# A change to a kernel

A Trainium2 kernel in raw Bass. Each change is traced through the code before it is run; then its result is given, and at the end why.

## The inputs

From the reference program:

~~~python
kernel_name = 'mk_gnn_ffn_d2_gnn_r32_d09f75'
~~~

The reference program's inputs, by name, type and shape:

~~~text
x: float32 [3125, 256]
src: int32 [50000]
dst: int32 [50000]
edge_weight: float32 [50000]
L0_gnn_W1: float32 [256, 256]
L0_gnn_W2: float32 [256, 256]
L0_ffn_gate_w: float32 [256, 8]
L0_ffn_gate_b: float32 [8]
L0_ffn_w1: float32 [8, 256, 1024]
L0_ffn_b1: float32 [8, 1024]
L0_ffn_w2: float32 [8, 1024, 256]
L0_ffn_b2: float32 [8, 256]
L1_gnn_W1: float32 [256, 256]
L1_gnn_a1_src: float32 [4, 64]
L1_gnn_a1_dst: float32 [4, 64]
L1_gnn_b1: float32 [256]
L1_gnn_ln_g: float32 [256]
L1_gnn_ln_b: float32 [256]
L1_gnn_W2: float32 [256, 256]
L1_gnn_a2_src: float32 [1, 256]
L1_gnn_a2_dst: float32 [1, 256]
L1_gnn_b2: float32 [256]
L1_ffn_W_gat: float32 [256, 16]
L1_ffn_att_src: float32 [4, 4]
L1_ffn_att_dst: float32 [4, 4]
L1_ffn_b_gat: float32 [16]
L1_ffn_ln_gamma: float32 [16]
L1_ffn_ln_beta: float32 [16]
L1_ffn_W1: float32 [4, 256, 512]
L1_ffn_b1: float32 [4, 512]
L1_ffn_W2: float32 [4, 512, 256]
L1_ffn_b2: float32 [4, 256]
L1_ffn_edge_index: int32 [2, 32768]
~~~

## The kernel

This version passes the check below. Parts that the changes do not touch are left out, as marked.

~~~python
from contextlib import ExitStack
import concourse.bass as bass
from concourse import mybir
P = 128
D = 256
N = 3125
T = 25
NP_ = T * P
TAIL = N - (T - 1) * P
U = 5
TURNS = T // U
E0 = 50000
B = 7
NBLK = 56
EPAD = NBLK * B * P
# ... lines 16 to 20 left out
VIS = NBLK * T + 4
TURNS2 = NBLK * T // 2 + 1
# ... lines 23 to 31 left out
CAP = 489
# ... lines 33 to 98 left out
    m.ps = ctx.enter_context(nc.psum_tensor("ps", [P, 8, 512], F32))
def alloc_edges(nc, ctx, m):
# ... lines 101 to 103 left out
    m.src = sb("src_t", [P, NBLK, B], U32)
    m.dw = sb("dw_t", [P, NBLK, 2, B])
    m.tiles = sb("tiles", [1, TURNS2], I32)
    m.blocks = sb("blocks", [1, TURNS2], I32)
    m.cum = sb("cum", [1, LEAD + NBLK], I32)
# ... lines 109 to 115 left out
def project(nc, m, name, kind, w, cols, heads=0, table=None, first=None, gat=0, bias=None, scales=(), puts=None, on_act=0, fetch=None):
# ... lines 117 to 121 left out
    with Phase(nc, name) as f:
# ... lines 123 to 162 left out
        with nc.Block() as block:
# ... lines 164 to 185 left out
            def _(v):
                step = Steps(v, s_f)
                def before(i):
# ... lines 189 to 195 left out
                    if first == "attention":
# ... lines 197 to 202 left out
                        v.sem_inc(s_div, 1)
# ... lines 204 to 357 left out
def visit_turn(nc, eng, m, i):
    tiles = eng.value_load(m.tiles[0:1, ds(i, 1)], min_val=0, max_val=(1 << 25) - 1)
    blocks = eng.value_load(m.blocks[0:1, ds(i, 1)], min_val=0, max_val=(1 << 24) - 1)
    def part(packed, k, bits, top):
        return nc.s_assert_within(eng.snap(packed // (1 << bits * k) % (1 << bits)), 0, top,
                                  skip_runtime_bounds_check_because="packed from smaller values")
    return [part(tiles, k, 5, NONE) for k in range(5)], [part(blocks, k, 6, NBLK - 1) for k in range(4)]
def visit_turns(eng, m):
    total = eng.value_load(m.cum[0:1, LEAD + NBLK - 1:LEAD + NBLK], min_val=NBLK, max_val=NBLK * T)
    return eng.snap((total + 1) // 2)
def blocks_done(sp, m, s_used, ahead, s_free, k):
    visits = sp.value_load(m.cum[0:1, LEAD + k:LEAD + k + 1], min_val=1, max_val=NBLK * T)
    sp.wait_ge(s_used, visits + ahead)
    sp.sem_inc(s_free, 1)
def follow(sp, m, s_rows, s_ready, s_used, ahead, s_free, rows=None, s_rowsin=None, s_dready=None):
    def load(b):
        sp.dma_start(rows[:, b % DEPTH, :], m.drows[b:b + 1, :].rearrange("o n -> (o n)").partition_broadcast(P)).then_inc(s_rowsin[b % DEPTH], 16)
    def loaded(b):
        sp.wait_ge(s_rowsin[b % DEPTH], 16 * (b // DEPTH + 1))
        sp.sem_inc(s_dready, 1)
# ... lines 378 to 382 left out
    for b in range(NBLK):
        sp.wait_ge(s_rows[b % DEPTH], 16 * B * (b // DEPTH + 1))
        sp.sem_inc(s_ready, 1)
        if b >= SLACK and b - SLACK + DEPTH < NBLK:
            blocks_done(sp, m, s_used, ahead, s_free, b - SLACK)
        if rows is not None:
            if b + DEPTH - SLACK < NBLK:
                load(b + DEPTH - SLACK)
            if b + 2 < NBLK:
                loaded(b + 2)
def gather_rows(pool, m, G, table, s_rows, s_free, loops=None):
    for b in range(NBLK):
# ... lines 395 to 403 left out
class Opening:
    def __init__(self, nc, f, m, A, S, hot, table):
        self.m, self.A, self.table = m, A, table
        XN = m.XN[:].rearrange("p t c -> p (t c)")
        self.raw = XN[0:NBLK, 0:2 * ROWE].bitcast(I32).rearrange("p (k e) -> p k e", k=2)
        self.rawf = XN[0:NBLK, 2 * ROWE:5 * ROWE].rearrange("p (k e) -> p k e", k=3)
        self.inb = XN[0:NBLK, 5 * ROWE:5 * ROWE + VIS]
        room = f.sb("inb2", [P, VIS])
        self.inb2 = room[0:NBLK, :]
# ... lines 413 to 415 left out
        self.bi = f.sb("bi", [NBLK, 2], I32)
        self.bf = f.sb("bf", [NBLK, 2])
        self.cnt = f.sb("cnt", [NBLK, 4])
        self.fifth = f.sb("fifth", [1, TURNS2], I32)
        self.half = f.sb("half", [1, 2, TURNS2])
        self.rows16 = f.sb("rows16", [NBLK, ROWE], U16)
# ... lines 422 to 428 left out
        self.s_w = f.sem("p_w")
# ... lines 430 to 451 left out
    def sync(self, sp, m):
# ... lines 453 to 465 left out
        for k, (name, n) in enumerate((("L0_gnn_W1", "c1"), ("L0_gnn_W2", "c2"), ("L1_gnn_W1", "g1"), ("L1_gnn_W2", "g2"),
                                       ("L0_ffn_gate_w", "gate"), ("L1_ffn_W_gat", "gat"))):
            wide = {"gate": NEXP, "gat": 16}[n] if n in ("gate", "gat") else D
            sp.dma_start(m.W[n][:, :, 0:wide], A[name].rearrange("(k p) n -> p k n", p=P)).then_inc(self.s_w, 16)
# ... lines 470 to 473 left out
        sp.wait_ge(self.s_w, 6 * 16)
# ... lines 475 to 503 left out
    def vector(self, v, m):
# ... lines 505 to 519 left out
        v.sem_inc(self.s_row, 1)
# ... lines 521 to 538 left out
        def column(k):
            out = (m.src[:], m.dw[:, :, 0, :], m.dw[:, :, 1, :])[k]
            v.wait_ge(self.s_tr, k + 1)
            v.tensor_copy(out.rearrange("p b j -> p j b"),
                          m.ps[:, (0, 5, 6)[k], 0:B * NBLK].rearrange("p (j b) -> p j b", j=B)).then_inc(self.s_cp, 1)
# ... lines 544 to 562 left out
        v.sem_inc(self.s_base, 1)
        v.wait_ge(self.s_sum, 1)
        step(v.tensor_copy(cnt[:, 1:2], m.ps[0:NBLK, 1, 0:1]))
        v.sem_inc(self.s_base, 1)
        step(v.tensor_tensor(cnt[:, 2:3], cnt[:, 1:2], cnt[:, 0:1], ALU.subtract))
        step(v.tensor_tensor(cnt[:, 3:4], bf[:, 0:1], cnt[:, 2:3], ALU.subtract))
        io = m.iota[0:NBLK, 0:VIS]
        step(v.tensor_scalar(inb2, io, cnt[:, 1:2], None, ALU.is_lt))
        step(v.scalar_tensor_tensor(out=inb, in0=io, scalar=cnt[:, 2:3], in1=inb2, op0=ALU.is_ge, op1=ALU.mult))
        v.sem_inc(self.s_base, 1)
        v.wait_ge(self.s_sum, 2)
        step(v.memset(m.cum[:], 0))
        v.sem_inc(self.s_vis, 1)
        step(v.tensor_copy(m.cum[:, LEAD:LEAD + NBLK], m.ps[0:1, 1, 0:NBLK]))
        for k in range(3):
            v.wait_ge(self.s_sum, 3 + k)
            step(v.tensor_copy(seq[k][:, 1:VIS + 1].rearrange("p (a c) -> p a c", a=3), m.ps[0:1, 2 + 3 * (k % 2):5 + 3 * (k % 2), 0:VIS // 3]))
            v.sem_inc(self.s_vis, 1)
# ... lines 581 to 584 left out
        step(v.scalar_tensor_tensor(out=bl, in0=bl, scalar=-float(NBLK - 1), in1=on, op0=ALU.add, op1=ALU.mult))
        step(v.tensor_scalar(bl, bl, float(NBLK - 1), None, ALU.add))
# ... lines 587 to 600 left out
        v.sem_inc(self.s_tables, 1)
        v.wait_ge(self.s_tab, 16 * TURNS)
    def tensor(self, pe, m):
        cnt = self.cnt
        pe.wait_ge(self.s_row, 1)
        for k in range(3):
            for j in range(B):
                last = pe.transpose(m.ps[:, (0, 5, 6)[k], j * NBLK:(j + 1) * NBLK], self.rawf[:, k, j * P:(j + 1) * P],
                                    m.ident[0:NBLK, 0:NBLK])
            last.then_inc(self.s_tr, 1)
        pe.wait_ge(self.s_base, 1)
        pe.matmul(m.ps[0:NBLK, 1, 0:1], m.upper[0:NBLK, 0:NBLK], cnt[:, 0:1], start=True, stop=True).then_inc(self.s_sum, 1)
        pe.wait_ge(self.s_base, 2)
        pe.transpose(m.ps[0:1, 1, 0:NBLK], cnt[:, 1:2], m.ident[0:NBLK, 0:NBLK]).then_inc(self.s_sum, 1)
        pe.wait_ge(self.s_base, 3)
        pe.wait_ge(self.s_cp, 3)
        for k, col in enumerate((cnt[:, 3:4], m.pcol[0:NBLK, 0:1], m.ones[0:NBLK, 0:1])):
            pe.wait_ge(self.s_vis, max(k, 1))
            for a in range(3):
                last = pe.matmul(m.ps[0:1, 2 + 3 * (k % 2) + a, 0:VIS // 3], col, self.inb[:, a * (VIS // 3):(a + 1) * (VIS // 3)],
                                 start=True, stop=True)
            last.then_inc(self.s_sum, 1)
        pe.wait_ge(self.s_tables, 1)
        pe.wait_ge(self.s_w, 6 * 16)
        for k in range(2):
            for b in range(2):
                last = pe.transpose(m.ps[:, 3, k * D + b * P:k * D + b * P + P], m.W["c1"][:, b, k * P:(k + 1) * P], m.ident[:])
        last.then_inc(self.s_wt, 1)
        pe.wait_ge(self.s_wc, 1)
        for b in range(2):
            for k in range(2):
                last = pe.matmul(m.ps[:, 4, b * D:(b + 1) * D], self.turned[:, k, b * P:(b + 1) * P], m.W["c2"][:, k, :],
                                 start=(k == 0), stop=(k == 1))
        last.then_inc(self.s_wm, 1)
# ... lines 635 to 695 left out
class CountEdges:
# ... lines 697 to 713 left out
    def vector(self, v, m):
# ... lines 715 to 727 left out
        v.sem_inc(self.s_cnt, 1)
# ... lines 729 to 820 left out
def convolve(nc, m, name, table, extra, into, fresh):
    with Phase(nc, name) as f:
        G = f.sb("G", [P, DEPTH, B, D])
        dw = f.sb("dw", [P, 2, 2, B])
        S = f.sb("S", [P, 2, B, P])
# ... lines 826 to 830 left out
        s_S = f.sem("S")
        s_mm = f.sem("mm")
        s_add = f.sem("add")
        beside = extra(f, S)
        with nc.Block() as block:
# ... lines 836 to 852 left out
            def _(v):
# ... lines 854 to 858 left out
                v.sem_inc(s_add, 1)
                def place(n, p, t, b):
                    if n is not p:
                        v.wait_ge(s_mm, n)
                        v.wait_ge(s_S, n - 1)
                    v.tensor_copy(dw[:, p, :, :], m.dw[:, ds(b, 1), :, :].rearrange("p o a j -> p (o a) j")).then_inc(s_dw, 1)
                    v.wait_ge(s_dw, n + 1)
                    for j in range(B):
                        ins = v.tensor_scalar(S[:, p, j, :], m.iota[:, ds(P * t, P)], dw[:, p, 0, j:j + 1],
                                              dw[:, p, 1, j:j + 1], ALU.is_equal, ALU.mult)
                    ins.then_inc(s_S, 1)
                def add(n, p, t):
                    v.wait_ge(s_mm, n + 2)
                    v.wait_ge(s_add, n + 1)
                    v.tensor_tensor(into[:, ds(t, 1), 0:D], into[:, ds(t, 1), 0:D],
                                    m.ps[:, p:p + 1, 0:D], ALU.add).then_inc(s_add, 1)
                t, b = visit_turn(nc, v, m, 0)
                place(0, 0, t[1], b[0])
                place(1, 1, t[2], b[1])
                add(0, 0, t[1])
                turns = visit_turns(v, m)
                with v.Fori(1, turns) as i:
                    t, b = visit_turn(nc, v, m, i)
                    place(2 * i, 0, t[1], b[0])
                    add(2 * i - 1, 1, t[0])
                    place(2 * i + 1, 1, t[2], b[1])
                    add(2 * i, 0, t[1])
                t, b = visit_turn(nc, v, m, turns)
                add(2 * turns - 1, 1, t[0])
            @block.tensor
            def _(pe):
                for x in beside:
                    x.tensor(pe, m)
                pe.sem_inc(s_mm, 1)
                turns = visit_turns(pe, m)
                with pe.Fori(0, turns) as i:
                    t, b = visit_turn(nc, pe, m, i)
                    for p in range(2):
                        n = 2 * i + p
                        pe.wait_ge(s_ready, b[p] + 1)
                        pe.wait_ge(s_S, n + 1)
                        for j in range(B):
                            ins = pe.matmul(m.ps[:, p, 0:D], S[:, p, j, :], G[:, ds(b[p] % DEPTH, 1), j, :],
                                            start=(j == 0), stop=(j == B - 1))
                        ins.then_inc(s_mm, 1)
def convolve_weighted(nc, m, name, table, w, extra, into):
    with Phase(nc, name) as f:
        G = f.sb("G", [P, DEPTH, B, D])
        dw = f.sb("dw", [P, 2, 2, B])
        S = f.sb("S", [P, 2, B, P])
        sums = f.sb("sums", [P, 2, D])
        turned = f.sb("turned", [P, 2, 2, P])
        s_tab = f.sem("tab")
        s_rows = [f.sem(f"rows{q}") for q in range(DEPTH)]
        s_ready = f.sem("ready")
        s_free = f.sem("free")
        s_dw = f.sem("dw")
        s_S = f.sem("S")
        s_mm = f.sem("mm")
        s_sums = f.sem("sums")
        s_tr = f.sem("tr")
        s_turned = f.sem("turned")
        s_w = f.sem("w")
        s_add = f.sem("add")
        beside = extra(f)
        with nc.Block() as block:
            @block.sync
            def _(sp):
                for i in range(TURNS):
                    sp.dma_start(table.rearrange("(t p) c -> p t c", p=P)[:, U * i:U * i + U, :],
                                 m.ACC[:, U * i:U * i + U, 0:D]).then_inc(s_tab, 16)
                sp.wait_ge(s_tab, 16 * TURNS)
                follow(sp, m, s_rows, s_ready, s_mm, 1, s_free)
            @block.gpsimd
            def _(pool):
                pool.wait_ge(s_tab, 16 * TURNS)
                gather_rows(pool, m, G, table, s_rows, s_free)
            @block.scalar
            def _(act):
                for x in beside:
                    x.load(act, m)
                def out_of_bank(n, p):
                    act.wait_ge(s_mm, n + 2)
                    act.copy(sums[:, p, :], m.ps[:, p, 0:D]).then_inc(s_sums, 1)
                def turn(n, p):
                    act.wait_ge(s_tr, n + 1)
                    act.copy(turned[:, p, :, :], m.ps[:, 2 + p, 0:2 * P].rearrange("p (k n) -> p k n", k=2)).then_inc(s_turned, 1)
                out_of_bank(0, 0)
                turn(0, 0)
                out_of_bank(1, 1)
                turn(1, 1)
                out_of_bank(2, 0)
                turn(2, 0)
                out_of_bank(3, 1)
                turns = visit_turns(act, m)
                with act.Fori(2, turns) as i:
                    turn(2 * i - 1, 1)
                    out_of_bank(2 * i, 0)
                    turn(2 * i, 0)
                    out_of_bank(2 * i + 1, 1)
                turn(2 * turns - 1, 1)
            @block.vector
            def _(v):
                for x in beside:
                    x.vector(v, m)
                v.sem_inc(s_add, 1)
                def place(n, p, t, b):
                    if n is not p:
                        v.wait_ge(s_mm, n)
                        v.wait_ge(s_S, n - 1)
                    v.tensor_copy(dw[:, p, :, :], m.dw[:, ds(b, 1), :, :].rearrange("p o a j -> p (o a) j")).then_inc(s_dw, 1)
                    v.wait_ge(s_dw, n + 1)
                    for j in range(B):
                        ins = v.tensor_scalar(S[:, p, j, :], m.iota[:, ds(P * t, P)], dw[:, p, 0, j:j + 1],
                                              dw[:, p, 1, j:j + 1], ALU.is_equal, ALU.mult)
                    ins.then_inc(s_S, 1)
                def add(n, p, t):
                    v.wait_ge(s_w, n + 1)
# ... lines 977 to 993 stand in the diff
            def _(pe):
                pe.sem_inc(s_mm, 1)
                def sum_up(n, p, b):
                    pe.wait_ge(s_ready, b + 1)
                    pe.wait_ge(s_S, n + 1)
                    for j in range(B):
                        ins = pe.matmul(m.ps[:, p, 0:D], S[:, p, j, :], G[:, ds(b % DEPTH, 1), j, :],
                                        start=(j == 0), stop=(j == B - 1))
                    ins.then_inc(s_mm, 1)
                def weigh(n, p):
                    pe.wait_ge(s_sums, n + 1)
                    for k in range(2):
                        ins = pe.transpose(m.ps[:, 2 + p, k * P:(k + 1) * P], sums[:, p, k * P:(k + 1) * P], m.ident[:])
                    ins.then_inc(s_tr, 1)
                    pe.wait_ge(s_turned, n + 1)
                    for k in range(2):
                        ins = pe.matmul(m.ps[:, 4 + p, 0:D], turned[:, p, k, :], w[:, k, :], start=(k == 0), stop=(k == 1))
                    ins.then_inc(s_w, 1)
                t, b = visit_turn(nc, pe, m, 0)
                sum_up(0, 0, b[0])
                sum_up(1, 1, b[1])
                weigh(0, 0)
                t, b = visit_turn(nc, pe, m, 1)
                sum_up(2, 0, b[0])
                weigh(1, 1)
                sum_up(3, 1, b[1])
                weigh(2, 0)
                turns = visit_turns(pe, m)
                with pe.Fori(2, turns) as i:
                    t, b = visit_turn(nc, pe, m, i)
                    sum_up(2 * i, 0, b[0])
                    weigh(2 * i - 1, 1)
                    sum_up(2 * i + 1, 1, b[1])
                    weigh(2 * i, 0)
                weigh(2 * turns - 1, 1)
class SelfLoops:
    def __init__(self, f, m, hc, H, loops, at):
        self.hc, self.H, self.loops, self.at = hc, H, loops, at
        self.es = f.sb("les", [P, T, H])
        self.top = f.sb("ltop", [P, H])
        self.tops = f.sb("ltops", [P, H])
        self.sc = f.sb("lsc", [P, -(-loops // P), H])
        self.left = f.sb("lleft", [P, T, 2 * H])
        self.s_v = f.sem("lv")
        self.s_top = f.sem("ltop")
        self.s_tops = f.sem("ltops")
        self.s_sc = f.sem("lsc")
        self.s_w = f.sem("lw")
        self.flat = f.sb("lflat", [H, 1])
        self.diag = f.sb("ldiag", [H, H])
        self.s_turn = f.sem("lturn")
        self.s_diag = f.sem("ldiag")
        self.s_wide = f.sem("lwide")
    def tensor(self, pe, m):
        if self.H == 1:
            return
        H = self.H
        pe.wait_ge(self.s_top, 1)
        pe.transpose(m.ps[0:H, 6, 0:P], self.top[:], m.ident[:]).then_inc(self.s_turn, 1)
        pe.wait_ge(self.s_diag, 1)
        pe.matmul(m.ps[:, 7, 0:H], m.ones[0:H, :], self.diag[:], start=True, stop=True).then_inc(self.s_wide, 1)
    def gpsimd(self, pool):
        if self.H > 1:
            return
        pool.wait_ge(self.s_top, 1)
        pool.partition_all_reduce(self.tops[:], self.top[:], P, bass.bass_isa.ReduceOp.max).then_inc(self.s_tops, 1)
    def scalar(self, act, m):
        act.wait_ge(self.s_sc, 1)
        act.activation(m.ACC[:, 0:-(-self.loops // P), self.hc:self.hc + self.H], self.sc[:], ACT.Exp).then_inc(self.s_w, 1)
    def vector(self, v, m):
        hc, H, at, es, sc, left = self.hc, self.H, self.at, self.es, self.sc, self.left
        ed = m.EDU[:, :, 0:H]
        bound = m.EDU[:, :, H:2 * H]
        step = Steps(v, self.s_v)
        step(v.tensor_copy(es[:], m.ACC[:, :, at:at + H]))
        step(v.tensor_scalar(es[:, T - 1, :], es[:, T - 1, :], m.pen[:, 0:1], None, ALU.add))
        v.tensor_reduce(self.top[:], es[:].rearrange("p t h -> p h t"), X_, ALU.max).then_inc(self.s_top, 1)
        if H > 1:
            v.wait_ge(self.s_turn, 1)
            step(v.tensor_reduce(self.flat[:], m.ps[0:H, 6, 0:P], X_, ALU.max))
            step(v.tensor_scalar(self.diag[:], m.ident[0:H, 0:H], self.flat[:, 0:1], None, ALU.mult))
            v.sem_inc(self.s_diag, 1)
            v.wait_ge(self.s_wide, 1)
            step(v.tensor_copy(self.tops[:], m.ps[:, 7, 0:H]))
        else:
            v.wait_ge(self.s_tops, 1)
        big = self.tops[:].rearrange("p (o h) -> p o h", o=1).broadcast_to([P, T, H])
        step(v.tensor_tensor(bound, ed, big, ALU.add))
        step(v.scalar_tensor_tensor(out=bound, in0=bound, scalar=SLOPE, in1=bound, op0=ALU.mult, op1=ALU.max))
        own = -(-self.loops // P)
        step(v.tensor_tensor(sc[:], m.ACC[:, 0:own, at:at + H], ed[:, 0:own, :], ALU.add))
        step(v.scalar_tensor_tensor(out=sc[:], in0=sc[:], scalar=SLOPE, in1=sc[:], op0=ALU.mult, op1=ALU.max))
        step(v.tensor_tensor(sc[:], sc[:], bound[:, 0:own, :], ALU.subtract))
        step(v.tensor_scalar(sc[:], sc[:], 0.0, None, ALU.min))
        step(v.tensor_scalar(sc[:, own - 1, :], sc[:, own - 1, :], m.own[:, 0:1], None, ALU.add))
        v.sem_inc(self.s_sc, 1)
        step(v.memset(m.ACC[:, own:T, 0:hc + H], 0.0))
        rest = m.EDU[:, :, 0:2 * H]
# ... lines 1092 to 1097 left out
        v.wait_ge(self.s_w, 1)
# ... lines 1099 to 1103 left out
def attend(nc, m, name, H, table, late):
    one = H == 1
    W = D + H
# ... lines 1107 to 1109 left out
    with Phase(nc, name) as f:
# ... lines 1111 to 1115 left out
        S = f.sb("S", [P, 2, B, P])
# ... lines 1117 to 1136 left out
        s_w = f.sem("w")
        s_dw = f.sem("dw")
        s_S = f.sem("S")
        s_msg = f.sem("msg")
        s_mm = f.sem("mm")
        s_add = f.sem("add")
        with nc.Block() as block:
# ... lines 1144 to 1152 left out
            def _(act):
                loops.scalar(act, m)
                turns = visit_turns(act, m)
                with act.Fori(0, turns) as i:
                    if not one:
                        _, blk = visit_turn(nc, act, m, i)
                    for p in range(2):
# ... lines 1160 to 1162 left out
                        if one:
                            act.activation(wt[:, p, :, :], z[:, p, :, :], ACT.Exp).then_inc(s_w, 1)
# ... lines 1165 to 1174 left out
                        ins.then_inc(s_w, 1)
            @block.vector
            def _(v):
# ... lines 1178 to 1186 left out
                v.sem_inc(s_add, 1)
# ... lines 1188 to 1213 left out
                def visit(n, p, t, b, b_next, t_after, b_after, t_last):
                    dst = m.dw[:, ds(b, 1), 0:1, :].rearrange("p o a j -> p (o a j)")
                    if one:
# ... lines 1217 to 1225 left out
                        v.wait_ge(s_w, n + 1)
# ... lines 1227 to 1253 left out
                def add(n, p, t):
                    v.wait_ge(s_mm, n + 3)
                    v.wait_ge(s_add, n + 1)
                    v.tensor_tensor(m.ACCX[:, ds(t, 1), 0:W], m.ACCX[:, ds(t, 1), 0:W],
                                    m.ps[:, p:p + 1, 0:W], ALU.add).then_inc(s_add, 1)
                t, b = visit_turn(nc, v, m, 0)
# ... lines 1260 to 1267 left out
                visit(0, 0, t[1], b[0], b[1], t[3], b[2], None)
                visit(1, 1, t[2], b[1], b[2], t[4], b[3], t[1])
                turns = visit_turns(v, m)
                with v.Fori(1, turns) as i:
                    t, b = visit_turn(nc, v, m, i)
                    visit(2 * i, 0, t[1], b[0], b[1], t[3], b[2], t[0])
                    visit(2 * i + 1, 1, t[2], b[1], b[2], t[4], b[3], t[1])
                t, b = visit_turn(nc, v, m, turns)
                add(2 * turns - 1, 1, t[0])
            @block.tensor
            def _(pe):
                loops.tensor(pe, m)
                pe.sem_inc(s_mm, 2)
# ... lines 1281 to 1288 left out
                def sums(n, p, b):
                    pe.wait_ge(s_S, n + 1)
                    if not one:
                        pe.wait_ge(s_msg, n + 1)
                        pe.wait_ge(s_w, n + 1)
                    if n is not p:
                        pe.wait_ge(s_add, n)
# ... lines 1296 to 1300 left out
                t, b = visit_turn(nc, pe, m, 0)
# ... lines 1302 to 1307 left out
                turns = visit_turns(pe, m)
                with pe.Fori(1, turns) as i:
                    t, b = visit_turn(nc, pe, m, i)
# ... lines 1311 to 1319 left out
def routing(nc, m, A, w, b2, b1r, b1):
# ... lines 1321 to 1324 left out
    with Phase(nc, "rt") as f:
# ... lines 1326 to 1370 left out
        with nc.Block() as block:
# ... lines 1372 to 1460 left out
            def _(v):
# ... lines 1462 to 1482 left out
                def place(g):
                    a, b = GROUPS[g]
                    n = b - a
                    eb = [P, NEXP, n]
                    oh = ohs[g][:].rearrange("p (e t) -> p e t", e=NEXP)[:, :, 1:n + 1]
                    Lg = L[:, :, a:b]
                    def over(x):
                        return x[:, a:b].rearrange("p (o t) -> p o t", o=1).broadcast_to(eb)
                    if g:
                        before = GROUPS[g - 1][1] - GROUPS[g - 1][0]
                        step(v.tensor_copy(ohs[g][:].rearrange("p (e t) -> p e t", e=NEXP)[:, :, 0:1],
                                           runs[g - 1][:].rearrange("p (e t) -> p e t", e=NEXP)[:, :, before:before + 1]))
                    v.wait_ge(s_log, b)
                    step(v.tensor_tensor(Lg, m.ps[:, g, 0:NEXP * n].rearrange("p (t e) -> p e t", e=NEXP),
                                         bias[:].rearrange("p (e o) -> p e o", o=1).broadcast_to(eb), ALU.add))
                    step(v.tensor_reduce(top[:, a:b], Lg.rearrange("p e t -> p t e"), X_, ALU.max))
                    step(v.tensor_tensor(oh, Lg, over(top), ALU.is_equal))
                    io8 = m.iota[:, 0:NEXP].rearrange("p (e o) -> p e o", o=1).broadcast_to(eb)
                    step(v.scalar_tensor_tensor(out=oh, in0=oh, scalar=-float(NEXP), in1=io8, op0=ALU.mult, op1=ALU.add))
                    step(v.tensor_reduce(ex[:, a:b], oh.rearrange("p e t -> p t e"), X_, ALU.min))
                    step(v.tensor_tensor(oh, oh, over(ex), ALU.is_equal))
                    step(v.tensor_tensor_scan(runs[g][:], masks[g][:], ohs[g][:], 0.0, ALU.mult, ALU.add))
                    v.sem_inc(s_oh, 1)
                    step(v.tensor_scalar(ex[:, a:b], ex[:, a:b], float(NEXP), None, ALU.add))
                    step(v.tensor_scalar(ex[:, a:b], ex[:, a:b], float(CAP), -1.0, ALU.mult, ALU.add))
                    step(v.tensor_tensor(Lg, Lg, over(top), ALU.subtract))
                    v.wait_ge(s_rank, g + 1)
                    step(v.tensor_tensor(tmp[:, :, a:b], m.ps[:, RANKS, 0:NEXP * n].rearrange("p (e t) -> p e t", e=NEXP), oh, ALU.mult))
                    step(v.tensor_reduce(pos[:, a:b], tmp[:, :, a:b].rearrange("p e t -> p t e"), X_, ALU.add))
                    step(v.tensor_scalar(kept[:, a:b], pos[:, a:b], float(CAP), None, ALU.is_le))
                    step(v.scalar_tensor_tensor(out=a_[:, a:b], in0=pos[:, a:b], scalar=float(CAP), in1=ex[:, a:b], op0=ALU.min, op1=ALU.add))
                    step(v.tensor_copy(m.gidx[:, a:b], a_[:, a:b]))
                    if g == 0:
                        v.wait_ge(s_io, 1)
                    step(v.tensor_tensor(a_[:, a:b], a_[:, a:b], node[:, a:b], ALU.subtract))
                    step(v.tensor_tensor(a_[:, a:b], a_[:, a:b], kept[:, a:b], ALU.mult))
                    step(v.tensor_tensor(a_[:, a:b], a_[:, a:b], node[:, a:b], ALU.add))
                    v.tensor_copy(idx[:, a:b], a_[:, a:b]).then_inc(s_idx, 1)
                v.wait_ge(s_bias, 16)
                for g in range(len(GROUPS)):
                    place(g)
                v.sem_inc(s_l, 1)
# ... lines 1525 to 1528 left out
def experts(nc, m, A, w, b2, b1):
    FT = HID // P
    with Phase(nc, "ex") as f:
# ... lines 1532 to 1540 left out
        s_w = [f.sem(f"w{q}") for q in range(2)]
# ... lines 1542 to 1553 left out
        last = CAP - 3 * P
        with nc.Block() as block:
# ... lines 1556 to 1560 left out
            def _(sp):
                def slots(q, e):
                    sp.dma_start(xin[:, q, :, :], m.slots[ds(CAP * e, 4 * P), :].rearrange("(s p) d -> p s d", p=P)).then_inc(s_in[q], 16)
                def store(q, e):
                    sp.wait_ge(s_z, e + 1)
                    sp.dma_start(m.yslots[ds(CAP * e, 3 * P), :].rearrange("(s p) d -> p s d", p=P), Z[:, q, 0:3, :]).then_inc(s_st[q], 16)
                    sp.dma_start(m.yslots[ds(CAP * e + 3 * P, last), :], Z[0:last, q, 3, :]).then_inc(s_st[q], 16)
                for q in range(2):
                    sp.sem_inc(s_w[q], 16)
                    sp.sem_inc(s_st[q], 16)
                for q in range(2):
                    slots(q, q)
                with sp.Fori(0, NEXP // 2 - 1) as i:
                    for q in range(2):
# ... lines 1575 to 1577 left out
                        load_expert(sp, A, w, q, e + 2, s_w[q])
# ... lines 1579 to 1584 left out
            def _(pe):
                pe.sem_inc(s_up, 2)
# ... lines 1587 to 1593 left out
                def up(e, q, i):
                    pe.wait_ge(s_w[q], 32 * i + 16)
# ... lines 1596 to 1610 left out
                pe.sem_inc(s_dn, 1)
# ... lines 1612 to 1624 left out
            def _(act):
                act.sem_inc(s_h, 2)
# ... lines 1627 to 1645 left out
            def _(v):
                tile_numbers(v, m, f, Steps(v, s_words))
                v.sem_inc(s_y, 4)
                with v.Fori(0, NEXP // 2) as i:
                    for q in range(2):
# ... lines 1651 to 1662 left out
                        v.sem_inc(s_turn, 1)
                        v.copy_predicated(Z[:, q, :, :], fin[:], Y[:]).then_inc(s_z, 1)
                        v.wait_ge(s_z, e + 1)
def tile_words(nc, pe, m, b):
    out = []
    for w in range(FWORDS):
        word = pe.value_load(m.words[0:1, ds(FWORDS * b + w, 1)], min_val=0, max_val=(1 << 25) - 1)
        for k in range(min(5, FB - 5 * w)):
            out.append(nc.s_assert_within(pe.snap(word // (1 << 5 * k) % 32), 0, T - 1,
                                          skip_runtime_bounds_check_because="packed from smaller values"))
# ... lines 1673 to 1696 left out
def last_stage(nc, m, A, out, need):
    H, C = GH, 16
    W = C + H
# ... lines 1700 to 1720 left out
    with Phase(nc, "la") as f:
# ... lines 1722 to 1726 left out
        S = f.sb("S", [P, 2, FB, P], BF16)
# ... lines 1728 to 1781 left out
        s_S = f.sem("S")
# ... lines 1783 to 1797 left out
        def place(where):
            if where in ("x2", "x3"):
                return m.XT[:, int(where[1]), :, :].rearrange("p k n -> p (k n)").rearrange("p (u d) -> p u d", u=U)
            return ys[:, where, :, :]
# ... lines 1802 to 1805 left out
        def mixable(i, e):
            return place(back[i, e][0]) if (i, e) in back else made(i, e)
        def stored(i, e):
            return m.ymix[e][CW * i:CW * (i + 1), :].rearrange("(t p) d -> p t d", p=P)
        with nc.Block() as block:
            @block.sync
            def _(sp):
# ... lines 1813 to 1837 left out
                for q, who in enumerate(back):
                    where, freed = back[who]
                    sp.wait_ge(s_x, done[freed])
                    sp.dma_start(place(where), stored(*who)).then_inc(s_ld[q], 16)
# ... lines 1842 to 1869 left out
            def _(act):
# ... lines 1871 to 1881 left out
                act.sem_inc(s_h, 2)
# ... lines 1883 to 1896 left out
            def _(v):
# ... lines 1898 to 1902 left out
                v.sem_inc(s_taken, 1)
# ... lines 1904 to 1910 left out
                v.sem_inc(s_arg, 1)
# ... lines 1912 to 1915 left out
                v.sem_inc(s_arg, 1)
# ... lines 1917 to 1923 left out
                v.sem_inc(s_edb, 1)
# ... lines 1925 to 1928 left out
                v.sem_inc(s_y, NPAIR)
# ... lines 1930 to 2023 left out
                v.sem_inc(s_var, 1)
# ... lines 2025 to 2042 left out
                v.sem_inc(s_d, 1)
# ... lines 2044 to 2162 left out
def program(nc, A, out, upto=99):
# ... lines 2164 to 2166 left out
    m.drows = nc.dram_tensor("drows", (NBLK, ROWE), U16).ap()
# ... lines 2168 to 2221 left out
~~~

## The check

Each version is built for the chip and then run in the instruction-level simulator with its race detector on. The run must end, and the outputs must be finite and agree with the reference within bounds. A version can fail by a data race, a semaphore race, a deadlock, NaN or inf, wrong values, a read of memory that it has not written, or a refusal by the build. The simulator fills memory that was never written with NaN and refuses most reads of bytes that still belong to an earlier tile.

## Change 1, to the kernel above

~~~diff
--- before.py
+++ after.py
@@ -977,17 +977,19 @@
                     v.wait_ge(s_add, n + 1)
                     v.tensor_tensor(into[:, ds(t, 1), 0:D], into[:, ds(t, 1), 0:D],
                                     m.ps[:, 4 + p:5 + p, 0:D], ALU.add).then_inc(s_add, 1)
+                def first_of(i):
+                    return visit_turn(nc, v, m, i)[0][1]
                 t, b = visit_turn(nc, v, m, 0)
                 place(0, 0, t[1], b[0])
                 place(1, 1, t[2], b[1])
-                add(0, 0, t[1])
                 turns = visit_turns(v, m)
                 with v.Fori(1, turns) as i:
                     t, b = visit_turn(nc, v, m, i)
                     place(2 * i, 0, t[1], b[0])
+                    add(2 * i - 2, 0, first_of(i - 1))
+                    place(2 * i + 1, 1, t[2], b[1])
                     add(2 * i - 1, 1, t[0])
-                    place(2 * i + 1, 1, t[2], b[1])
-                    add(2 * i, 0, t[1])
+                add(2 * turns - 2, 0, first_of(turns - 1))
                 t, b = visit_turn(nc, v, m, turns)
                 add(2 * turns - 1, 1, t[0])
             @block.tensor
~~~

### Trace

1. Diff, in order. (a) A helper `first_of(i)` loads turn i again and returns its `t[1]`. (b) `add(0, 0, t[1])` leaves the prologue. (c) In the loop, `add(2 * i - 2, 0, first_of(i - 1))` now stands between the two places, and `add(2 * i - 1, 1, t[0])` moves behind `place(2 * i + 1, ...)`; `add(2 * i, 0, ...)` goes. (d) After the loop `add(2 * turns - 2, 0, first_of(turns - 1))` is new. Touched: `into`, PSUM banks 4 and 5, `s_w`, `s_add`, `s_S`, `m.tiles`.

2. Coverage of visits. Trip i=1 adds 0 and 1, trip i=2 adds 2 and 3, trip i=10 adds 18 and 19. The last trip, i=turns-1, adds 2·turns-4 and 2·turns-3; the tail adds 2·turns-2 and 2·turns-1. Every visit is added once, in ascending order.

3. Does each add hit the right tile? Visit 2i is placed with turn i's `t[1]`, so visit 2i-2 belongs to turn i-1's `t[1]`, which is `first_of(i - 1)`. For visit 2i-1 the code still uses turn i's `t[0]`, as before. At i=1 the index is 0. For the tail, `min_val=NBLK` gives turns at least 28, and turns-1 is at most 699 under `TURNS2` = 701. The helper keeps its own result, so `t` and `b` of the current turn stay intact for `place(2 * i + 1, 1, t[2], b[1])`.

4. Accumulation into `into`. `add` waits `v.wait_ge(s_add, n + 1)`; after the opening increment the value is 1, so add(0) goes on, and add(1) needs 2, which add(0) gives. At the tail add(2·turns-2) needs 2·turns-1, supplied by 2·turns-2 earlier adds plus the opening one. Two adds to one tile are therefore separated by a completion wait.

5. Can the new order hang? At i=1: place(2) waits `s_mm` ≥ 2, met by sum_up(0). add(0) waits `s_w` ≥ 1, from weigh(0), which PE issues after sum_up(1); place(1) is already done. place(3) waits `s_mm` ≥ 3, from sum_up(1). add(1) waits `s_w` ≥ 2, from weigh(1), after sum_up(2), served by place(2). In general add(2i-2) needs at most place(2i-1), and add(2i-1) at most place(2i). At the tail add(2·turns-2) needs sum_up(2·turns-1), placed in the last trip; the last weigh follows without further places. ScalarE copies need only `s_mm` and `s_tr`. No cycle appears.

6. Is bank 4+p still read before PE overwrites it? `weigh` has no wait on `s_add`, so the order must come through `s_S`. PE issues sum_up(n+1) before weigh(n); hence weigh(n+2) follows sum_up(n+3), whose `pe.wait_ge(s_S, n + 1)` means place(n+3) is complete. For n=0: weigh(2) needs place(3), and VectorE now issues place(2), add(0), place(3). For n=1: weigh(3) needs place(4), behind add(1). For n=18, place(21) stands behind add(18); for n=19, place(22) stands behind add(19). The read always precedes the deciding place.

7. Formerly an intervening add's `s_add` wait also confirmed completion; now add(0) is directly followed by place(3). Is issue order enough? The Trainium skill's tensor page calls VectorE's queue strict FIFO, while the vector page warns that a same-engine read-after-write needs a semaphore. Here the later instruction does not consume add(0)'s result; the question is whether place(3)'s final increment can precede add(0)'s read. The vector page's DRAIN account says a next op does not start until the pipe empties, with unheld ops starting earlier. Before that increment stand seven `tensor_scalar` ops and `v.wait_ge(s_dw, n + 1)` on a copy issued after the add. Further, only the last `tensor_scalar` carries `s_S`, and PE reads all seven S blocks on it, so the passing code relies on the same completion order. PE must then run sum_up(3), which closes it.

8. S and dw slots: place(n) waits `s_mm` ≥ n, meaning visit n-2 is summed, and `s_S` ≥ n-1, meaning place(n-2) has finished reading dw. Neither wait moved. Banks 0 and 1 are protected by PE's own `s_sums` order, untouched.

9. Operands: PSUM bank plus SBUF on VectorE, one PSUM input, as before. The helper adds two loads and unpacked scalars per call; register limits are not printed, and two turns' worth in a loop looks modest.

10. Nothing found fails. The riskiest access is add(n)'s bank read against weigh(n+2), closed by `pe.wait_ge(s_S, n + 1)` in sum_up(n+3). Forecast: it passes.

Verdict before the run: it passes the check (chance of passing: 86 in 100).

### Result

The version failed with a data race.

~~~text
PsumBankConflict: PSUM bank conflict (core 0): PE WRITE(ps) and the earlier DVE READ(ps) both use PSUM bank 5, partitions 0-31, and nothing orders them: the earlier instruction is DVE instruction #1685 and engine PE is only synchronized with DVE instructions through #1684.
Prior Instruction I-5374 : DVE TensorTensor out=[dt.float32@X_set:R[DVE_tmp_5381][[6656, 128], [1, 256]]] in=[dt.float32@X_set:R[DVE_tmp_5381][[6656, 128], [1, 256]], dt.float32@ps_set+2560:[[4096, 128], [1, 256]]] op=AluOpType.add  update:S[c1_add]++1
Current Instruction I-5948 :  PE Matmult wait:S[c1_turned]>=R[PE_tmp_5942] out=[dt.float32@ps_set+2560:[[4096, 128], [1, 256]]] in=[dt.float32@W_c1_set:[[512, 128], [1, 256]], dt.float32@c1_turned_set+256:[[512, 128], [1, 128]]] start_tensor_calc=True stop_tensor_calc=False tile_size=(128, 128) tile_position=(0, 0) 
~~~

## Trying a fix

The message sets a PE matmul that writes bank 5, `weigh` with p=1, against a VectorE `add` read of bank 5, DVE instruction #1685; PE is synchronized only through #1684. Inside the loop, `weigh(n)` follows `sum_up(n + 1)`, whose `s_S` wait reaches a place behind `add(n - 2)`. The last `weigh(2 * turns - 1, 1)` has no such sum_up: its newest `s_S` wait covers place(2·turns-1). Moving `add(2 * i - 1, 1, t[0])` behind `place(2 * i + 1, ...)` put add(2·turns-3) after that final place, so nothing orders its read before the write. PE must see that add complete. After add(k), `s_add` is k+2, so 2·turns-1 is the count. Bank 4 stays closed by place(2·turns-1); one wait before the last weigh suffices and keeps the new order.

~~~diff
--- before.py
+++ after.py
@@ -1028,4 +1028,5 @@
                     sum_up(2 * i + 1, 1, b[1])
                     weigh(2 * i, 0)
+                pe.wait_ge(s_add, 2 * turns - 1)
                 weigh(2 * turns - 1, 1)
 class SelfLoops:
~~~

The wait reaches 2·turns-1 only once add(2·turns-3) is complete, so the bank 5 read precedes the last write. That add needs `s_w` at 2·turns-2, given by weigh(2·turns-3), which PE has already issued; no cycle arises. The later increments of `s_add` come from adds chained behind the counted ones, so no semaphore race is expected. The remaining risk is a hidden second conflict or PE register pressure, and both look small. Chance of passing: 93 in 100.

The patched version ran through, but was refused by a rule of the check.

~~~text
negative_wait: it waits on a semaphore against a negative constant, or a register that may be negative, for which a chip waits for ever: leave such a wait out: ['DVE_tmp_5421', 'PE_tmp_5944']
loaded_wait: it waits on a semaphore against a value that is loaded from memory and that nothing bounds; a chip waits for ever on a negative one: load it with value_load(min_val=, max_val=), which asserts them, or wait against max(value, 0): ['DVE_tmp_5421', 'PE_tmp_5944']
~~~

### A second try, on top of the first

The run ended, so the bank 5 conflict is gone; the first patch fell short in how it wrote its count. PE_tmp_5944 is likely its `2 * turns - 1`. DVE_tmp_5421 is likely the same expression in change 1's tail: `add(2 * turns - 2, 0, ...)` waits on `s_w` and `s_add` for n + 1. `turns` comes from a loaded total; without its lower bound of 28 turns, subtracting 1 may give -1. The accepted tail waits come to `2 * turns`. A repair has to give these waits counts with no net subtraction: open `s_add` at 2 and `s_w` at 1, and raise add's two waits to n + 2. Value 2·turns of `s_add` then still means add(2·turns-3) is complete, and value 2·turns of `s_w` means weigh(2·turns-2).

~~~diff
--- before.py
+++ after.py
@@ -962,5 +962,5 @@
                 for x in beside:
                     x.vector(v, m)
-                v.sem_inc(s_add, 1)
+                v.sem_inc(s_add, 2)
                 def place(n, p, t, b):
                     if n is not p:
@@ -974,6 +974,6 @@
                     ins.then_inc(s_S, 1)
                 def add(n, p, t):
-                    v.wait_ge(s_w, n + 1)
-                    v.wait_ge(s_add, n + 1)
+                    v.wait_ge(s_w, n + 2)
+                    v.wait_ge(s_add, n + 2)
                     v.tensor_tensor(into[:, ds(t, 1), 0:D], into[:, ds(t, 1), 0:D],
                                     m.ps[:, 4 + p:5 + p, 0:D], ALU.add).then_inc(s_add, 1)
@@ -996,4 +996,5 @@
             def _(pe):
                 pe.sem_inc(s_mm, 1)
+                pe.sem_inc(s_w, 1)
                 def sum_up(n, p, b):
                     pe.wait_ge(s_ready, b + 1)
@@ -1028,5 +1029,5 @@
                     sum_up(2 * i + 1, 1, b[1])
                     weigh(2 * i, 0)
-                pe.wait_ge(s_add, 2 * turns - 1)
+                pe.wait_ge(s_add, 2 * turns)
                 weigh(2 * turns - 1, 1)
 class SelfLoops:
~~~

Each wait rises by exactly what its semaphore's opening gained, so the order proven by the last run stays. The tail counts become 2·turns-2+2 and 2·turns, neither negative even for turns of zero. The other users of `s_w` and `s_add` in this phase are printed and covered. The risk is that the rule judges an intermediate 2·turns-2 by itself, but the accepted `add(2 * turns - 1, ...)` has the same form. Chance of passing: 88 in 100.

The patched version passed the check.

The last run confirms that the bank 5 conflict and the wait refusals are gone; the patched version was not run on a chip. The PE wait cures the conflict. It stands before the whole of the last `weigh`, so it also holds back that weigh's transposes, which write bank 3 and did not need it. The shifted counts keep every wait's meaning, so the second try changes nothing that a chip would do and only satisfies the check. The second try said that a repair has to avoid a net subtraction; the message also allows a wait against `max(value, 0)`. No run tested the `s_w` and `s_add` shifts apart. A wait on `s_add` inside `weigh` is another place to mend.

## Why change 1 failed

`weigh` waited on no `s_add`. Before the change, `add(2 * i - 1, 1, t[0])` stood before `place(2 * i + 1, ...)`, so the last place covered it.

The rule is the PSUM page's in the Trainium skill: two engines on one bank and quadrant at once raise an error or corrupt data. On trn2 the matmul and the add could collide in this way if they overlap in time; this was not run on a chip. Without any overlap in time the fault remains: if the matmul comes first, add(2·turns-3) reads the product of visit 2·turns-1 in place of its own.

The refusal of the first try follows another rule: a wait's count must be shown not to be negative, since a chip waits for ever on a negative one. Here `min_val=NBLK` makes the real counts positive, so what was missing was a bound that the check accepts. The messages name only registers; that these hold `2 * turns - 1` is inferred, and the last run agrees with it.

The trace in hindsight. Step 6 went wrong. It states "weigh(n+2) follows sum_up(n+3)" and concludes "The read always precedes the deciding place", but the numbers tried were n=0, 1, 18 and 19, all with a later place. The last trip was never run for this hazard, although steps 2, 3 and 5 did visit the tail.

Step 10 rests on the same missing `sum_up`. Step 5 noted that "the last weigh follows without further places" and used it only to exclude a hang. Step 6 had rightly seen that `weigh` has no wait on `s_add`.

Step 3 derived at least 28 turns and used this for the index. The trace did not ask whether the check would accept that bound for the new tail's wait counts, which the first try's run refused. The patched version keeps the new order and writes those counts without a net subtraction.

To carry over. When a read is moved behind the instruction whose semaphore used to cover a later PSUM overwrite, recheck the final iterations: cover borrowed from a next iteration's signal is missing where no next iteration exists.
